# A change to a kernel

A Trainium2 kernel in raw Bass. Each change is traced through the code before it is run; then its result is given, and at the end why.

## The inputs

From the reference program:

~~~python
kernel_name = 'mk_decoder_postln_d4_seqx_r8_c3b6ec'
~~~

The reference program's inputs, by name, type and shape:

~~~text
x: float32 [8, 128, 256]
ctx_1024: float32 [8, 128, 128]
fside_BxSx2_0: float32 [8, 128, 2]
mask_BxS2_bf1: bool [8, 128]
L0_attn_Win: float32 [12320, 256]
L0_attn_Wout: float32 [256, 2048]
L0_attn_A_log: float32 [32]
L0_attn_dt_bias: float32 [32]
L0_attn_conv_w_x: float32 [32, 64, 4]
L0_attn_conv_w_b: float32 [32, 128, 4]
L0_attn_conv_w_c: float32 [32, 128, 4]
L0_xattn_Wq: float32 [256, 256]
L0_xattn_Wkv: float32 [128, 512]
L0_xattn_Wout: float32 [256, 256]
L0_xattn_bout: float32 [256]
L0_ffn_Wr: float32 [256, 8]
L0_ffn_br: float32 [8]
L0_ffn_Wd: float32 [8, 256, 16]
L0_ffn_bd: float32 [8, 16]
L0_ffn_Wu: float32 [8, 16, 256]
L0_ffn_bu: float32 [8, 256]
L1_attn_W_x: float32 [96, 256]
L1_attn_W_dt: float32 [256, 64]
L1_attn_b_dt: float32 [256]
L1_attn_A_log: float32 [256, 16]
L1_attn_D: float32 [256]
L1_xattn_Wq: float32 [256, 256]
L1_xattn_bq: float32 [256]
L1_xattn_Wk: float32 [128, 256]
L1_xattn_bk: float32 [256]
L1_xattn_Wv: float32 [128, 256]
L1_xattn_bv: float32 [256]
L1_xattn_Wkv_dca: float32 [128, 512]
L1_xattn_bkv_dca: float32 [512]
L1_xattn_qn_w: float32 [16]
L1_xattn_qn_b: float32 [16]
L1_xattn_kn_w: float32 [16]
L1_xattn_kn_b: float32 [16]
L1_xattn_kn_dca_w: float32 [16]
L1_xattn_kn_dca_b: float32 [16]
L1_xattn_Wo: float32 [256, 256]
L1_xattn_bo: float32 [256]
L1_ffn_w1: float32 [704, 256]
L1_ffn_w2: float32 [256, 704]
L1_ffn_w3: float32 [704, 256]
L2_attn_Wq: float32 [256, 256]
L2_attn_bq: float32 [256]
L2_attn_Wk: float32 [256, 256]
L2_attn_bk: float32 [256]
L2_attn_Wv: float32 [256, 256]
L2_attn_bv: float32 [256]
L2_attn_Wo: float32 [256, 256]
L2_attn_bo: float32 [256]
L2_xattn_Wq: float32 [256, 2048]
L2_xattn_Wk: float32 [128, 1024]
L2_xattn_Wv: float32 [128, 1024]
L2_xattn_Wo: float32 [2048, 256]
L2_ffn_weight: float32 [256, 256]
L2_ffn_scale: float32 [256]
L2_ffn_expert_masks: float32 [32, 256, 256]
L2_ffn_router_w: float32 [32, 256]
L3_attn_Wq: float32 [256, 256]
L3_attn_Wk: float32 [256, 256]
L3_attn_Wv: float32 [256, 256]
L3_attn_Wo: float32 [256, 256]
L3_xattn_Wq: float32 [256, 256]
L3_xattn_Wkv: float32 [128, 512]
L3_xattn_Wout: float32 [256, 256]
L3_xattn_bout: float32 [256]
L3_ffn_w_gate: float32 [704, 256]
L3_ffn_w_up: float32 [704, 256]
L3_ffn_w_down: float32 [256, 704]
L3_ffn_up_reorder_index: int32 [256]
L3_ffn_down_reorder_index: int32 [704]
~~~

## The kernel

This version passes the check below. Parts that the changes do not touch are left out, as marked.

~~~python
from collections import namedtuple
from contextlib import ExitStack
import numpy as np
import concourse.bass as bass
from concourse import mybir
F32 = mybir.dt.float32
F32R = mybir.dt.float32r
BF16 = mybir.dt.bfloat16
F16 = mybir.dt.float16
I32 = mybir.dt.int32
U16 = mybir.dt.uint16
ALU = mybir.AluOpType
ACT = mybir.ActivationFunctionType
AX = mybir.AxisListType
P = 128
B = 8
D = 256
DC = D // P
T = B * P
SSM_H = 32
# ... lines 21 to 28 left out
        self.sem = ctx.enter_context(nc.semaphore(name))
        self.base = 0
        self.here = 0
    def up(self, trips=1):
        self.here += trips
        return self.sem
    def at(self, n):
        return n + (self.base + CREDIT + 1)
# ... lines 37 to 39 left out
class Chain:
    def __init__(self, nc, ctx, name):
        self.sem = ctx.enter_context(nc.semaphore(name))
        self.n = 0
        self.loop = None
    def then(self, eng, ins):
        self.n += 1
        ins.then_inc(self.sem, 1)
        eng.wait_ge(self.sem, self.n if self.loop is None else self.loop + self.n)
    def enter(self, i, per_trip):
        self.before, self.per_trip = self.n, per_trip
        self.loop = i * per_trip
    def leave(self, trips):
        assert self.n - self.before == self.per_trip, (self.n - self.before, self.per_trip)
        self.n = self.before + trips * self.per_trip
        self.loop = None
def rows(a):
    k = a.shape[0] // P
    return a.reshape(k, P, -1).transpose(1, 0, 2).reshape(P, -1)
def tall(a):
    out = np.zeros((-(-a.shape[0] // P) * P, a.shape[1]), a.dtype)
    out[:a.shape[0]] = a
    return out
def padded(a):
# ... lines 64 to 69 stand in the diff
def column(v):
    return np.asarray(v).reshape(-1, P).T
def swap_pairs(w):
    n = w.shape[1]
    return w.reshape(w.shape[0], n // 2, 2)[:, :, ::-1].reshape(w.shape[0], n)
def pack_rope_attention(i, pre):
    wq, wkv = i[pre + "Wq"], i[pre + "Wkv"]
    wk, wv = wkv[:, :D], wkv[:, D:]
    return [("wq", rows(wq)), ("wq_swapped", rows(swap_pairs(wq))), ("wk", wk), ("wk_swapped", swap_pairs(wk)),
            ("wv", wv), ("wo", rows(i[pre + "Wout"])), ("bo", everywhere(i[pre + "bout"]))]
def pack_self_attention(i, pre, bias):
    out = [("wq", rows(i[pre + "Wq"].T)), ("wk", rows(i[pre + "Wk"].T)), ("wv", rows(i[pre + "Wv"].T)),
           ("wo", rows(i[pre + "Wo"].T))]
    if bias:
        out += [("bq", column(i[pre + "bq"])), ("bk", column(i[pre + "bk"])), ("bv", everywhere(i[pre + "bv"])),
                ("bo", everywhere(i[pre + "bo"]))]
# ... lines 86 to 88 left out
def pack(i, name):
    pre = name + "_"
    if name in ("L0_xattn", "L3_xattn"):
        return pack_rope_attention(i, pre)
    if name in ("L2_attn", "L3_attn"):
        return pack_self_attention(i, pre, name == "L2_attn")
    if name == "L0_attn":
        return [("wo", rows(i[pre + "Wout"].T)), ("w_dt", rows(i[pre + "Win"][-SSM_H:].T)), ("a_log", everywhere(i[pre + "A_log"])),
                ("dt_bias", everywhere(i[pre + "dt_bias"])),
                ("conv", np.stack([ssm_tiles(i[pre + "conv_w_x"], i[pre + "conv_w_b"], i[pre + "conv_w_c"])[h] for h in range(SSM_H // 2)], 1)
                 .reshape(P, -1))]
    if name == "L1_xattn":
        H, hd = 16, 16
        heads = lambda a: a.reshape(-1, H, 2 * hd)
        keys = lambda a: heads(a)[:, :, :hd].reshape(-1, D)
        values = lambda a: heads(a)[:, :, hd:].reshape(-1, D)
        w = np.concatenate([i[pre + "Wk"], i[pre + "Wv"]], axis=1)
        b = np.concatenate([i[pre + "bk"], i[pre + "bv"]])[None]
        w_dca, b_dca = i[pre + "Wkv_dca"], i[pre + "bkv_dca"][None]
        n = P - DCA
        none = np.zeros((1, D), b.dtype)
        by_token = lambda first, rest: np.concatenate([np.repeat(first, n, axis=0), np.repeat(rest, DCA, axis=0)])
        norm = [(k, np.tile(i[pre + k], P // hd)[:, None]) for k in ("qn_w", "qn_b", "kn_w", "kn_b", "kn_dca_w", "kn_dca_b")]
        return [("wq", rows(i[pre + "Wq"])), ("bq", everywhere(i[pre + "bq"])), ("wk", keys(w)), ("wv", values(w)),
                ("wk_dca", w_dca[:, :D]), ("wv_dca", w_dca[:, D:]), ("bk", by_token(keys(b), b_dca[:, :D])),
                ("bv", np.concatenate([by_token(values(b), none), by_token(none, b_dca[:, D:])], axis=1)),
                ("wo", rows(i[pre + "Wo"])), ("bo", everywhere(i[pre + "bo"])), *norm]
    if name == "L2_xattn":
        by_head = lambda a: a.reshape(a.shape[0], -1, P).transpose(2, 1, 0).reshape(P, -1)
        return [("wq", by_head(i[pre + "Wq"])), ("wk", by_head(i[pre + "Wk"])), ("wv", by_head(i[pre + "Wv"])), ("wo", rows(i[pre + "Wo"]))]
    if name == "L0_ffn":
# ... lines 120 to 126 stand in the diff
        return [("wx_dt", rows(wx[:, :RANK])), ("wx_bc", rows(np.concatenate([bc, bc, bc], axis=1))), ("w_dt", i[pre + "W_dt"].T),
                ("b_dt", column(i[pre + "b_dt"])), ("a_log", rows(i[pre + "A_log"])), ("d", column(i[pre + "D"]))]
    if name == "L1_ffn":
        return [("up", np.concatenate([rows(i[pre + "w1"].T), rows(i[pre + "w3"].T)], axis=1)),
                ("down", rows(tall(i[pre + "w2"].T)))]
    if name == "L2_ffn":
        return [("router", rows(i[pre + "router_w"].T)), ("weight", rows(i[pre + "weight"].T)), ("scale", everywhere(i[pre + "scale"]))]
    if name == "L3_ffn":
        return [("gate", rows(tall(i[pre + "w_gate"]))), ("up", rows(tall(i[pre + "w_up"]))), ("down", rows(i[pre + "w_down"])),
                ("count", everywhere(np.arange(HID, dtype=np.float32)))]
    return []
def ssm_tiles(x, b, c):
    n = SSM_H // 2
    x = x.reshape(n, 1, P, -1)
    b, c = b.reshape(n, 2, P, -1), c.reshape(n, 2, P, -1)
    return np.concatenate([x, b, c], axis=1).transpose(0, 2, 1, 3)
def ssm_weights(w):
    n = SSM_H // 2
    wx, wz, wb, wc, _ = np.split(w, np.cumsum([SSM_H * 64, SSM_H * 64, SSM_H * P, SSM_H * P]))
    tiles = ssm_tiles(wx, wb, wc).transpose(0, 3, 2, 1).reshape(n, D, 5 * P)
    z = wz.reshape(n, P, D).transpose(0, 2, 1)
    tiles = np.concatenate([tiles, np.zeros_like(z)], axis=2).reshape(n, DC, P, 2, 3 * P).transpose(0, 3, 2, 1, 4)
    return tiles, wz.T.reshape(DC, P, 4, 4 * P).transpose(2, 1, 0, 3)
# ... lines 150 to 181 left out
    at, out = 0, {}
# ... lines 183 to 204 left out
class Program:
    def __init__(self, nc, dram, layouts, out, ctx):
        self.nc, self.dram, self.layouts, self.out = nc, dram, layouts, out
        sb = lambda name, shape, dt=F32: ctx.enter_context(nc.sbuf_tensor(name, shape, dt))
        self.psum = ctx.enter_context(nc.psum_tensor("psum", [P, 8 * 512], F32))
        self.bank = [self.psum[:, n * 512:(n + 1) * 512] for n in range(8)]
# ... lines 211 to 225 left out
    def c(self, name):
        at, n = self.layouts["const"][0][name]
        return self.const[:, at:at + n]
    def c16(self, name):
        at, n = CONST16[name]
        return self.const16[:, at:at + n]
    def w(self, name):
        at, n = self.layouts[SUBLAYERS[self.sub]][0][name]
        return self.arena[self.sub % 2][:, at:at + n]
    def wc(self, name, chunks):
        return self.w(name).rearrange("p (k n) -> p k n", k=chunks)
# ... lines 237 to 248 left out
    def _(sync):
        for sig in p.signals.values():
            sync.sem_inc(sig.sem, CREDIT)
def load_inputs(p, x, const):
    nc, s = p.nc, p.s
    with nc.Block(no_gpsimd_drain=True) as block:
        @block.sync
        def _(sync):
            for dst, src in ((p.X[:, :, :], x), (p.const[:, :], const)):
                sync.dma_start(dst, src).then_inc(s.loaded.up(16), 16)
            n = p.layouts[SUBLAYERS[p.sub]][1]
            if n:
                sync.dma_start(p.arena[p.sub % 2][:, :n], p.dram[SUBLAYERS[p.sub]]).then_inc(s.loaded.up(16), 16)
            sync.wait_ge(s.loaded.sem, s.loaded.at(s.loaded.here - 1))
# ... lines 263 to 267 left out
            nc.vector.tensor_copy(p.c16("ident"), p.c("ident"))
# ... lines 269 to 279 left out
        def _(pe):
            for b in range(B):
                for c in range(DC):
                    ins = nc.tensor.transpose(p.bank[b // 2][:, (b % 2 * DC + c) * P:(b % 2 * DC + c + 1) * P],
                                              p.X[:, b, c * P:(c + 1) * P], p.c("ident"))
                if b % 2:
                    ins.then_inc(s.xT_psum.up(), 1)
        @block.scalar
        def _(act):
            for j in range(B // 2):
                act.wait_ge(s.xT_psum.sem, s.xT_psum.at(j))
                xT_out(nc.scalar.copy, p, j, p.bank[j])
    p.close()
def xT_out(copy, p, j, bank):
    dst = p.XT[:, :, 2 * j * P:(2 * j + 2) * P].rearrange("p c (b t) -> p b c t", b=2)
    return copy(dst, bank[:, :].rearrange("p (b c t) -> p b c t", b=2, c=DC))
def epilogue(p, O=None, y=None, bias=None, last=False):
    nc, s, bank = p.nc, p.s, p.bank
    with ExitStack() as ctx, nc.Block(no_gpsimd_drain=True) as block:
        sb = lambda name, shape, dt=F32: ctx.enter_context(nc.sbuf_tensor(f"{name}_{p.sub}", shape, dt))
        OT = sb("OT", [P, B, DC, P]) if O is not None else None
# ... lines 301 to 304 left out
        added = sb("added", [P, B, D]) if y is not None or O is not None else None
        J = B // 2
        @block.sync
        def _(sync):
            if p.weights_total is not None:
                sync.wait_ge(s.weights_loaded.sem, p.weights_total)
            if last:
                for j in range(J):
                    sync.wait_ge(s.x_ready.sem, s.x_ready.at(j))
                    sync.dma_start(p.out[:, 2 * j:2 * j + 2, :], p.X[:, 2 * j:2 * j + 2, :]).then_inc(s.stored.up(16), 16)
                sync.wait_ge(s.stored.sem, s.stored.at(s.stored.here - 1))
        @block.tensor
        def _(pe):
            for j in range(J + 1):
                if O is not None and j < J:
                    for b in (2 * j, 2 * j + 1):
                        for c in range(DC):
                            k = b % 2 * DC + c
                            ins = nc.tensor.transpose(bank[4 + j][:, k * P:(k + 1) * P], O[:, b, c * P:(c + 1) * P],
                                                      p.c("ident"))
                    ins.then_inc(s.oT_psum.up(), 1)
# ... lines 326 to 339 stand in the diff
                    pe.wait_ge(s.x_ready.sem, s.x_ready.at(j))
                    for b in (2 * j, 2 * j + 1):
                        for c in range(DC):
                            k = b % 2 * DC + c
                            ins = nc.tensor.transpose(bank[4 + j][:, k * P:(k + 1) * P], p.X[:, b, c * P:(c + 1) * P],
                                                      p.c("ident"))
                    ins.then_inc(s.xT_psum.up(), 1)
        @block.scalar
        def _(act):
            if O is not None:
                for j in range(J):
                    act.wait_ge(s.oT_psum.sem, s.oT_psum.at(j))
                    nc.scalar.copy(OT[:, 2 * j:2 * j + 2, :, :].rearrange("p b c t -> p (b c t)"), bank[4 + j][:, :]
                                   ).then_inc(s.oT_ready.up(), 1)
            for j in range(J + 2):
# ... lines 355 to 358 left out
                if j >= 2 and not last:
                    act.wait_ge(s.xT_psum.sem, s.xT_psum.at(j - 2))
                    xT_out(nc.scalar.copy, p, j - 2, bank[4 + j - 2])
# ... lines 362 to 388 left out
        def _(pool):
            if bias is not None:
                both = bias.rearrange("p (o n) -> p o n", o=1).broadcast_to([P, 2, D])
                for j in range(J):
                    nc.gpsimd.tensor_tensor(p.X[:, 2 * j:2 * j + 2, :], p.X[:, 2 * j:2 * j + 2, :], both, ALU.add
                                            ).then_inc(s.bias_added.up(), 1)
# ... lines 395 to 400 left out
        for kind, _, eng in kinds:
# ... lines 402 to 413 left out
def project(p, QT, KT, V, rope, cross, scale, biased, heads):
    nc, s, bank = p.nc, p.s, p.bank
# ... lines 416 to 424 left out
    with ExitStack() as ctx, nc.Block(no_gpsimd_drain=True) as block:
# ... lines 426 to 431 left out
        def _(pool):
            nc.gpsimd.memset(by_head[:, :, :, 0, hd], 1.0)
            nc.gpsimd.memset(V[:, :, heads * (hd + 1):], 0.0)
        @block.sync
        def _(sync):
            p.load_next(sync)
# ... lines 438 to 455 left out
        def _(act):
            for n, name, k in tiles.of("act"):
                act.wait_ge(s.tile_ready.sem, s.tile_ready.at(n))
                if name == "wv":
                    ins = nc.scalar.copy(values(k), of_head(bank[n % 8][:, :]))
                else:
                    dst = (QT if name == "wq" else KT)[:, k[0], k[1] * 512:(k[1] + 1) * 512]
                    ins = nc.scalar.mul(dst, bank[n % 8][:, :], scale if name == "wq" else 1.0)
                ins.then_inc(s.tile_out_act.up(), 1)
        @block.vector
        def _(dve):
            for n, name, k in tiles.of("dve"):
# ... lines 468 to 476 left out
                dst = (QT if name[:2] == "wq" else KT)[:, k[0], half]
# ... lines 478 to 490 left out
def attend(p, QT, KT, V, O, heads, causal=False, parts=((0, P),), beside=None):
    nc, s, bank = p.nc, p.s, p.bank
# ... lines 493 to 502 left out
    with ExitStack() as ctx, nc.Block(no_gpsimd_drain=True) as block:
        sb = lambda name, shape, dt=F32: ctx.enter_context(nc.sbuf_tensor(f"{name}_{p.sub}", shape, dt))
# ... lines 505 to 515 left out
        half = sb("half", [P, 2, D]) if np_ == 2 else None
# ... lines 517 to 521 left out
        group = lambda r: slice(32 * r, 32 * r + 32)
        @block.sync
        def _(sync):
            sync.dma_start(pick_bits[:, :], p.dram["pick"][:, (np_ - 1) * 4 * P:np_ * 4 * P]).then_inc(s.loaded.up(16), 16)
        @block.gpsimd
        def _(pool):
            nc.gpsimd.memset(pieces[:, :, :], 0.0).then_inc(s.values_spread.up(), 1)
            for b in range(B):
# ... lines 530 to 533 left out
                for c in range(DC):
                    ins = nc.gpsimd.tensor_tensor(K1[:, b % 2, c, :, :], KT[:, c:c + 1, t].broadcast_to([P, per_row, P]),
                                                  within.rearrange("p (h o) -> p h o", o=1).broadcast_to([P, per_row, P]), ALU.mult)
                    ins.then_inc(s.operands_ready.up(), 1)
# ... lines 538 to 542 left out
        def _(pe):
            def score(u, r):
                b, c0 = u // per_b, (u % per_b) * span
                if r == 0:
                    pe.wait_ge(s.operands_ready.sem, s.operands_ready.at(b * DC + c0 + span - 1))
# ... lines 548 to 560 left out
                    ins = nc.tensor.matmul(score_bank(r)[:, :], p.c16("ident"), p.c16("after_row"), start=False, stop=True)
                ins.then_inc(s.scores_ready.up(), 1)
            def turn_limits(u):
                pe.wait_ge(s.limits_ready.sem, s.limits_ready.at(u))
                nc.tensor.transpose(turned, pieces[:, u % 2, :], p.c16("ident")).then_inc(s.limitsT_psum.up(), 1)
# ... lines 566 to 577 left out
                        nc.tensor.matmul(exponents[r][:, :], p.c16("ident"), p.c16("before_row"), start=False, stop=False)
# ... lines 579 to 607 left out
                        ins = nc.tensor.transpose(turned_bank(k)[:, slot * P:(slot + 1) * P], heads_read[:, u % 2, k, slot, :], p.c("ident"))
# ... lines 609 to 635 left out
        def _(act):
            nc.scalar.preload_act_table(ACT.Exp)
            def copy_read(u):
                for k in range(np_):
# ... lines 640 to 642 left out
                    nc.scalar.copy(heads_read[:, u % 2, k, :, :].rearrange("p h q -> p (h q)"), raw_bank(k)[:, :]).then_inc(s.read_copied.up(), 1)
            for u in range(U + 2):
                if u < U:
                    act.wait_ge(s.limitsT_psum.sem, s.limitsT_psum.at(u))
                    nc.scalar.copy(piecesT[:, u % 2, :], turned).then_inc(s.limitsT_ready.up(), 1)
                if u >= 2 and np_ == 1:
                    copy_read(u - 2)
                if u < U:
# ... lines 651 to 653 left out
                    for k in range(2):
                        nc.scalar.activation(PT[:, u % 2, 2 * k:2 * k + 2, :, :].rearrange("p r h q -> p (r h q)"),
                                             p.psum[:, (2 + 2 * k) * 512:(4 + 2 * k) * 512], ACT.Exp).then_inc(s.probs_ready.up(), 1)
# ... lines 657 to 705 left out
    nc, s, bank = p.nc, p.s, p.bank
    with ExitStack() as ctx, nc.Block(no_gpsimd_drain=True) as block:
        sb = lambda name, shape, dt=F32: ctx.enter_context(nc.sbuf_tensor(name, shape, dt))
# ... lines 709 to 712 left out
        def _(sync):
            sync.dma_start(position[:, :], pos).then_inc(s.loaded.up(16), 16)
            sync.dma_start(p.ctxT[:, :], ctxT).then_inc(s.weights_loaded.up(16), 16)
            sync.wait_ge(s.weights_loaded.sem, s.weights_loaded.at(15))
        @block.tensor
        def _(pe):
            pe.wait_ge(s.loaded.sem, s.loaded.at(15))
            for half in range(2):
                ins = nc.tensor.matmul(bank[half][:, :], p.c("angle")[0:2, :], position[:, half * 512:(half + 1) * 512],
                                       start=True, stop=True)
            ins.then_inc(s.tile_ready.up(), 1)
# ... lines 724 to 737 left out
        def _(act):
            act.wait_ge(s.x_ready.sem, s.x_ready.at(0))
            nc.scalar.activation(p.sin[:, :], angle[:, :], ACT.Sin)
            nc.scalar.activation(p.cos[:, :], turns[:, :], ACT.Sin, bias=p.tiny[:, 2:3], scale=-1.0)
    p.close()
def attention_sublayer(p, heads, rope=False, cross=False, biased=False, causal=False):
    nc = p.nc
    with ExitStack() as ctx:
        sb = lambda name, shape, dt=F32: ctx.enter_context(nc.sbuf_tensor(f"{name}_{p.sub}", shape, dt))
        QT, KT, V = sb("QT", [P, DC, T]), sb("KT", [P, DC, T]), sb("V", [P, B, D + heads + 32])
        O = sb("O", [P, B, D])
# ... lines 749 to 751 left out
def two_part_attention(p):
    nc, s, bank = p.nc, p.s, p.bank
    H, hd = 16, 16
    n_main = P - DCA
    with ExitStack() as ctx:
        sb = lambda name, shape, dt=F32: ctx.enter_context(nc.sbuf_tensor(f"{name}_{p.sub}", shape, dt))
        QT, KT, V = sb("QT", [P, DC, T]), sb("KT", [P, DC, T]), sb("V", [P, B, 2 * (D + H) + 32])
        O = sb("O", [P, B, D])
        ternary = p.ternary
        with ExitStack() as inner:
# ... lines 762 to 771 left out
            with nc.Block(no_gpsimd_drain=True) as block:
                @block.sync
                def _(sync):
                    p.load_next(sync)
                @block.gpsimd
                def _(pool):
# ... lines 778 to 784 left out
                    nc.gpsimd.tensor_copy(token(ctx_dca)[:, :, n_main:], token(p.ctxT)[:, :, n_main:]
                                          ).then_inc(s.operands_ready.up(), 1)
                @block.tensor
                def _(pe):
                    wq = p.wc("wq", DC)
                    for n, (kind, k) in enumerate(tiles):
                        if n >= 8:
                            pe.wait_ge(s.tile_out_dve.sem, s.tile_out_dve.at(n - 8))
                        if kind == "k" and k == 0:
                            pe.wait_ge(s.operands_ready.sem, s.operands_ready.at(0))
                        for b in ((k,) if kind == "v" else (2 * k, 2 * k + 1)):
                            t = slice(b * P, (b + 1) * P)
                            dst = bank[n % 8][:, b % 2 * D:(b % 2 + 1) * D]
# ... lines 798 to 824 left out
            with nc.Block(no_gpsimd_drain=True) as block:
                @block.vector
                def _(dve):
# ... lines 828 to 849 left out
                    for j in range(B // 2):
                        dve.wait_ge(s.xT_psum.sem, s.xT_psum.at(B // 2 + j))
                        dst, src = transposed(1, j)
# ... lines 853 to 857 left out
                def _(act):
# ... lines 859 to 868 left out
                    for j in range(B // 2):
                        act.wait_ge(s.xT_psum.sem, s.xT_psum.at(j))
                        dst, src = transposed(0, j)
# ... lines 872 to 883 left out
                                ins = nc.tensor.transpose(bank[n][:, at * P:(at + 1) * P], raw[k][:, b, c * P:(c + 1) * P], p.c("ident"))
# ... lines 885 to 888 left out
def grouped_attention(p):
    nc, s, bank = p.nc, p.s, p.bank
    H, KV = 16, 8
    G = H // 4
    N = B * G
    with ExitStack() as ctx:
        sb = lambda name, shape, dt=F32: ctx.enter_context(nc.sbuf_tensor(name, shape, dt))
# ... lines 896 to 909 left out
        OT = sb("OT_g", [P, 2, 4, P])
# ... lines 911 to 916 left out
        wo = p.wc("wo", H)
# ... lines 918 to 922 left out
        with nc.Block(no_gpsimd_drain=True) as block:
            @block.sync
            def _(sync):
                sync.dma_start(mask_u8[:, :], p.dram["mask_columns"]).then_inc(s.loaded.up(16), 16)
                sync.dma_start(row_u8[:, :], p.dram["mask_row"]).then_inc(s.loaded.up(16), 16)
                sync.dma_start(values[:, :, :], p.dram["ctx_rows"]).then_inc(s.loaded.up(16), 16)
            @block.gpsimd
            def _(pool):
                pool.wait_ge(s.loaded.sem, s.loaded.at(47))
                p.pool_chain.then(pool, nc.gpsimd.tensor_copy(mask[:, :], mask_u8[:, :]))
                nc.gpsimd.tensor_scalar(neg_row[:, :], row_u8[:, :], 1.0, -NEG, ALU.subtract, ALU.mult).then_inc(s.masked_ready.up(), 1)
                nc.gpsimd.tensor_tensor(values[:, :, :], values[:, :, :], mask[:, :].rearrange("p (b o) -> p b o", o=1).broadcast_to([P, B, P]), ALU.mult
                                        ).then_inc(s.operands_ready.up(), 1)
            @block.tensor
            def _(pe):
# ... lines 938 to 944 left out
                pe.wait_ge(s.operands_ready.sem, s.operands_ready.at(0))
# ... lines 946 to 954 left out
            def _(act):
                nc.scalar.copy(XT_hi[:, :, :], p.XT[:, :, :]).then_inc(s.x_ready.up(), 1)
                for j in range(H // 2):
                    act.wait_ge(s.tile_ready.sem, s.tile_ready.at(j))
                    nc.scalar.activation(M[:, 0, 2 * j:2 * j + 2, :, :].rearrange("p h c n -> p (h c n)"), bank[j][:, :], ACT.Copy, scale=scale
                                         ).then_inc(s.tile_out_act.up(), 1)
                for j in range(0, H // 2, 2):
                    act.wait_ge(s.tile_ready.sem, s.tile_ready.at(H // 2 + j))
                    nc.scalar.copy(onward[:, 2 * j:2 * j + 2, :].rearrange("p h n -> p (h n)"), bank[j][:, :])
# ... lines 964 to 976 left out
        with nc.Block(no_gpsimd_drain=True) as block:
            @block.sync
            def _(sync):
                p.load_next(sync)
                for n, (at, cols, _, _, _) in enumerate(fp8.jobs):
                    if n >= 2:
                        sync.wait_ge(s.wq_ready.sem, s.wq_ready.at(n - 2))
                    sync.dma_start(stage[:, n % 2, :cols], p.dram["L3_ffn"][:, at:at + cols]).then_inc(staged[n % 2].up(16), 16)
# ... lines 985 to 1014 left out
                        ins = nc.tensor.transpose(psumT[n % 2][:, h * P:(h + 1) * P], probs[:, n % 2, h, :], p.c("ident"))
# ... lines 1016 to 1044 left out
            def _(act):
                nc.scalar.preload_act_table(ACT.Exp)
                for n in range(N + 3):
# ... lines 1048 to 1055 left out
                    if n >= 3:
# ... lines 1057 to 1059 left out
                        nc.scalar.copy(OT[:, (n - 3) % 2, :, :].rearrange("p h t -> p (h t)"), psumO[(n - 3) % 2][:, :]).then_inc(s.oT_ready.up(), 1)
# ... lines 1061 to 1111 left out
        sb = lambda name, shape, dt=F32: ctx.enter_context(p.nc.sbuf_tensor(name, shape, dt))
        where = p.layouts["L3_ffn"][0]
        self.jobs, self.at, total = [], [], 0
        for which, name in enumerate(("gate", "up", "down")):
# ... lines 1116 to 1128 left out
    then = lambda ins: p.dve_chain.then(dve, ins)
# ... lines 1130 to 1135 left out
def quantise_x(p, dve, fp8, xq, xtop, xby, xback, v, big, inv):
    nc = p.nc
    then = lambda ins: p.dve_chain.then(dve, ins)
# ... lines 1139 to 1146 left out
    for lo in (0, 4):
# ... lines 1148 to 1151 left out
        dst = xq[:, rows_, :].rearrange("p b n -> p (b n)")
# ... lines 1153 to 1159 left out
        sb = lambda name, shape, dt=F32: ctx.enter_context(p.nc.sbuf_tensor(name, shape, dt))
# ... lines 1161 to 1165 left out
        of = lambda name: p.arena[sub % 2][:, p.layouts["L1_ffn"][0][name][0]:sum(p.layouts["L1_ffn"][0][name])]
# ... lines 1167 to 1173 left out
        then = lambda ins: self.p.dve_chain.then(dve, ins)
# ... lines 1175 to 1180 left out
def fp8_weights(p, up16, down16, spread, then_x):
    nc, s, bank = p.nc, p.s, p.bank
    jobs, top = p.fp8.jobs, p.fp8.top
    with ExitStack() as ctx, nc.Block(no_gpsimd_drain=True) as block:
        sb = lambda name, shape, dt=F32: ctx.enter_context(nc.sbuf_tensor(name, shape, dt))
        diag = sb("diag", [P, len(jobs), P])
        index = sb("index", [P, HC], I32)
# ... lines 1188 to 1192 left out
        def _(sync):
            sync.dma_start(index[:, :], p.dram["down_index"]).then_inc(s.loaded.up(16), 16)
        @block.vector
        def _(dve):
            then = lambda ins: p.dve_chain.then(dve, ins)
            for n, (_, _, K, _, _) in enumerate(jobs):
                nc.vector.tensor_scalar(diag[:K, n, :], p.c("ident")[:K, :], top[:K, n:n + 1], None, ALU.mult).then_inc(s.wq_ready.up(), 1)
            dve.wait_ge(s.loaded.sem, s.loaded.at(15))
            then(nc.vector.tensor_copy(indexf[:, :], index[:, :]))
            for c in range(HC):
                ins = nc.vector.tensor_scalar(perm[:KH[c], c, :], p.w("count")[:KH[c], :], indexf[:KH[c], c:c + 1], None, ALU.is_equal)
            ins.then_inc(s.operands_ready.up(), 1)
            then_x(dve)
        @block.tensor
        def _(pe):
# ... lines 1208 to 1213 left out
                    ins = nc.tensor.transpose(wide(n % 2)[:m, k * P:k * P + K], p.fp8.of(n)[:, k * P:k * P + m], p.c16("ident")[:K, :K])
                ins.then_inc(s.wT_psum.up(), 1)
            pe.wait_ge(s.wT_ready.sem, s.wT_ready.at(len(jobs) - 1))
            pe.wait_ge(s.operands_ready.sem, s.operands_ready.at(0))
# ... lines 1218 to 1240 left out
    nc, s, bank = p.nc, p.s, p.bank
    with ExitStack() as ctx:
        sb = lambda name, shape, dt=F32: ctx.enter_context(nc.sbuf_tensor(f"{name}_{p.sub}", shape, dt))
# ... lines 1244 to 1253 left out
        up = sb("up", [P, 2, HID])
# ... lines 1255 to 1270 left out
                def _(sync):
                    p.load_next(sync)
                @block.vector
                def _(dve):
                    then_x(dve)
# ... lines 1276 to 1304 left out
                            ins = nc.tensor.transpose(wide(6 + r)[:KH[c], c * P:(c + 1) * P], hq[:, r, c * P:c * P + KH[c]], p.c16("ident"))
# ... lines 1306 to 1389 left out
def state_space(p):
    nc, s, bank = p.nc, p.s, p.bank
    PAIRS, TILES, TAPS = SSM_H // 2, 5, 4
    weights_here = (s.weights0, s.weights1)
    with ExitStack() as ctx:
        sb = lambda name, shape, dt=F32: ctx.enter_context(nc.sbuf_tensor("ssm_" + name, shape, dt))
        gated = sb("gated", [P, PAIRS, T])
        at = p.layouts[SUBLAYERS[p.sub + 1]][1]
# ... lines 1398 to 1405 left out
        with ExitStack() as inner:
# ... lines 1407 to 1431 left out
            with ExitStack() as first, nc.Block(no_gpsimd_drain=True) as block:
# ... lines 1433 to 1437 left out
                def _(sync):
                    for g in range(4):
                        landed = s.loaded if g == 0 else s.weights0
                        sync.dma_start(z_raw[g].rearrange("p (c n) -> p c n", c=DC), p.dram["ssm_z"][g]).then_inc(landed.up(16), 16)
                    p.load_next(sync)
# ... lines 1443 to 1487 left out
                def _(act):
                    nc.scalar.copy(XT_hi[:, :, :], p.XT[:, :, :]).then_inc(s.x_ready.up(), 1)
                    nc.scalar.activation(a[:, :], p.w("a_log"), ACT.Exp).then_inc(s.exp_ready.up(), 1)
                    act.wait_ge(s.loaded.sem, s.loaded.at(15))
                    nc.scalar.copy(z_split[0][0][:, :], z_raw[0]).then_inc(s.hq_ready.up(), 1)
# ... lines 1493 to 1500 left out
                def _(dve):
# ... lines 1502 to 1520 left out
                    R = SSM_H
# ... lines 1522 to 1542 left out
            with nc.Block(no_gpsimd_drain=True) as block:
# ... lines 1544 to 1593 left out
                def _(pe):
# ... lines 1595 to 1598 left out
                    def step(m, r, has_a, has_b, has_next, trips):
# ... lines 1600 to 1608 left out
                        def decay_sums(pair_m, g):
                            half, head = g // 2, g % 2
                            R = 3 * SSM_H
                            to = decay_bank(g)
                            pick = lambda sign: third[:R, sign, bass.ds(pair_m * 2 + head, 1)].broadcast_to([R, P])
                            nc.tensor.matmul(to[:, :], p.c16("ident"), p.c16("before_row"), start=True, stop=False)
# ... lines 1615 to 1638 left out
                                ins = nc.tensor.transpose(bank[6 + half][:, b % 4 * P:(b % 4 + 1) * P], xs[:, b * P:(b + 1) * P], p.c("ident"))
# ... lines 1640 to 1676 left out
                def _(act):
                    def step(m, r, has_a, has_b, has_next, trips):
# ... lines 1679 to 1683 left out
                        def silu(m, r, tile):
# ... lines 1685 to 1687 left out
                            dst = xs[:, :] if tile == 0 else bc[r][tile - 1][:, :]
                            nc.scalar.activation(dst, conv[:, (r + tile) % 2, :], ACT.Silu).then_inc(s.conv_silu.up(trips), 1)
# ... lines 1690 to 1713 left out
                        if has_b:
                            act.wait_ge(s.y_part.sem, s.y_part.at(m * 4 + -1))
                            act.wait_ge(s.gated_ready.sem, s.gated_ready.at(m + -2))
                            nc.scalar.copy(y_copy[:, :], p.psum[:, 4 * 512:6 * 512]).then_inc(s.y_copied.up(trips), 1)
                            act.wait_ge(s.squares_summed.sem, s.squares_summed.at(m + -2))
                            nc.scalar.activation(square[:, :], p.psum[:, 4 * 512:6 * 512], ACT.Square).then_inc(s.square_ready.up(trips), 1)
# ... lines 1720 to 1784 left out
        zeros = sb("zeros", [P, 512], BF16)
        wo = p.wc("wo", PAIRS)
        turned = lambda n: p.psum[:, (4 + 2 * (n % 2)) * 512:(6 + 2 * (n % 2)) * 512]
        with nc.Block(no_gpsimd_drain=True) as block:
            @block.gpsimd
            def _(pool):
                two = p.c("ones").rearrange("p (o n) -> p o n", o=1).broadcast_to([P, 2, P])
                halves = lambda a: a.rearrange("p (o n) -> p o n", o=2)
                for n in range(PAIRS):
                    if n >= 2:
                        pool.wait_ge(s.pv_done.sem, s.pv_done.at(n - 2))
                    p.pool_chain.then(pool, nc.gpsimd.tensor_tensor(halves(wo_part[0][:, n % 2, :]), halves(wo[:, n, :]), two, ALU.mult))
                    nc.gpsimd.tensor_tensor(wo_part[1][:, n % 2, :], wo[:, n, :], wo_part[0][:, n % 2, :].bitcast(F32), ALU.subtract
                                            ).then_inc(s.split_ready.up(), 1)
            @block.vector
            def _(dve):
                then = lambda ins: p.dve_chain.then(dve, ins)
                nc.vector.memset(zeros[:, :], 0.0).then_inc(s.added.up(), 1)
# ... lines 1803 to 1806 left out
                def scale(n):
                    if n >= 2:
                        dve.wait_ge(s.oT_psum.sem, s.oT_psum.at(n - 2))
                    nc.vector.tensor_tensor(
                        scaled[:, n % 2, :].rearrange("p (k n) -> p k n", n=64), gated[:, n, :].rearrange("p (k n) -> p k n", n=64),
                        squares[:, n, :].rearrange("p (k o) -> p k o", o=1).broadcast_to([P, 2 * B, 64]), ALU.mult).then_inc(s.scaled_ready.up(), 1)
# ... lines 1813 to 1829 left out
                        nc.tensor.matmul(bank[b // 2][:, at:at + P], p.XT[:, c, b * P:(b + 1) * P], p.c("ident"), start=(at == 0), stop=False)
# ... lines 1831 to 1835 left out
                        ins = nc.tensor.transpose(turned(n)[:, b * P:(b + 1) * P], scaled[:, n % 2, b * P:(b + 1) * P], p.c("ident"))
# ... lines 1837 to 1850 left out
                    ins = nc.tensor.matmul(bank[j][:, :], p.c16("ident"), zeros[:, :], start=False, stop=True)
                ins.then_inc(s.y_ready.up(), 1)
            @block.scalar
            def _(act):
                act.wait_ge(s.moments_ready.sem, s.moments_ready.at(0))
                nc.scalar.activation(squares[:, :, :], squares[:, :, :], ACT.Sqrt).then_inc(s.deviation_ready.up(), 1)
                for n in range(PAIRS):
                    act.wait_ge(s.oT_psum.sem, s.oT_psum.at(n))
                    if n >= 2:
                        act.wait_ge(s.pv_done.sem, s.pv_done.at(n - 2))
                    nc.scalar.copy(scaledT[0][:, n % 2, :, :].rearrange("p b t -> p (b t)"), turned(n)).then_inc(s.oT_ready.up(), 1)
                act.wait_ge(s.y_ready.sem, s.y_ready.at(0))
                nc.scalar.copy(p.X[:, :, :].rearrange("p b n -> p (b n)"), p.psum[:, 0:4 * 512])
        p.close()
        epilogue(p, last=p.last)
def low_rank_experts(p):
    nc, s, bank = p.nc, p.s, p.bank
    E, R, K = 8, 16, 2
    BONUS = 3.0 * (1.0 - 1 / 625)
    with ExitStack() as ctx:
        sb = lambda name, shape, dt=F32: ctx.enter_context(nc.sbuf_tensor(name, shape, dt))
        logits = sb("logits", [P, B, E])
        gates = sb("gates", [P, B, E])
        small = sb("gate_small", [P, B])
        above = sb("above", [P, B, E, E])
        same = sb("same", [P, B, E, E])
# ... lines 1877 to 1887 stand in the diff
            @block.tensor
            def _(pe):
                for b in range(B):
                    for c in range(DC):
                        ins = nc.tensor.matmul(bank[0][:, b * E:(b + 1) * E], p.XT[:, c, b * P:(b + 1) * P], wr[:, c, :],
                                               start=(c == 0), stop=(c == DC - 1))
                ins.then_inc(s.tile_ready.up(), 1)
                for b in range(B):
                    for c in range(DC):
                        ins = nc.tensor.matmul(bank[1 + b // 4][:, b % 4 * P:(b % 4 + 1) * P], p.XT[:, c, b * P:(b + 1) * P], wd[:, c, :],
# ... lines 1898 to 1905 stand in the diff
                    ins = nc.tensor.transpose(bank[5 + b // 4][:, b % 4 * P:(b % 4 + 1) * P], h[:, b, :], p.c("ident"))
                ins.then_inc(s.hT_psum.up(), 1)
            @block.scalar
            def _(act):
# ... lines 1910 to 1916 stand in the diff
            def _(dve):
                then = lambda ins: p.dve_chain.then(dve, ins)
                dve.wait_ge(s.tile_ready.sem, s.tile_ready.at(0))
                then(nc.vector.tensor_tensor(logits[:, :, :], bank[0][:, :B * E].rearrange("p (b e) -> p b e", b=B),
                                             row("br").broadcast_to([P, B, E]), ALU.add))
                then(nc.vector.tensor_scalar(logits[:, :, :], logits[:, :, :], BONUS, None, ALU.add))
                then(nc.vector.tensor_reduce(small[:, :], logits[:, :, :], AX.X, ALU.max))
                nc.vector.tensor_tensor(logits[:, :, :], logits[:, :, :], over_last(small[:, :]), ALU.subtract
                                        ).then_inc(s.dt_ready.up(), 1)
                dve.wait_ge(s.exp_ready.sem, s.exp_ready.at(0))
# ... lines 1927 to 1938 stand in the diff
                then(nc.vector.tensor_reduce(rank[:, :, :], same[:, :, :, :], AX.X, ALU.add))
# ... lines 1940 to 1958 stand in the diff
    E = 32
    mask_loaded = (s.mask_loaded0, s.mask_loaded1, s.mask_loaded2, s.mask_loaded3)
    with ExitStack() as ctx:
        sb = lambda name, shape, dt=F32: ctx.enter_context(nc.sbuf_tensor(name, shape, dt))
        x16 = sb("x16", [P, 2, DC, T], F16)
        ternary = sb("ternary", [P, DC * D], F16)
        gates = sb("gates32", [P, E, B])
        acc = sb("acc32", [P, B, D])
        mask = sb("expert_mask", [P, 4, DC * D])
        expert = sb("expert", [P, 2, DC, D], F16)
        gate = sb("gate_now", [P, 2, B])
        over_last = lambda a: a.rearrange("p (b o) -> p b o", o=1).broadcast_to([P, B, E])
        with ExitStack() as inner, nc.Block(no_gpsimd_drain=True) as block:
            sb2 = lambda name, shape, dt=F32: inner.enter_context(nc.sbuf_tensor(name, shape, dt))
            logits = sb2("logits32", [P, B, E])
            probs = sb2("probs32", [P, B, E])
# ... lines 1975 to 1977 left out
            router = p.wc("router", DC)
            @block.sync
            def _(sync):
                p.load_next(sync)
            @block.tensor
            def _(pe):
                for b in range(B):
                    for c in range(DC):
                        ins = nc.tensor.matmul(bank[0][:, b * E:(b + 1) * E], p.XT[:, c, b * P:(b + 1) * P], router[:, c, :],
                                               start=(c == 0), stop=(c == DC - 1))
                ins.then_inc(s.tile_ready.up(), 1)
            @block.scalar
            def _(act):
                act.wait_ge(s.dt_ready.sem, s.dt_ready.at(0))
                nc.scalar.activation(probs[:, :, :], logits[:, :, :], ACT.Exp).then_inc(s.exp_ready.up(), 1)
            @block.vector
            def _(dve):
# ... lines 1995 to 1998 left out
                nc.vector.tensor_tensor(logits[:, :, :], scores, over_last(top[:, :]), ALU.subtract).then_inc(s.dt_ready.up(), 1)
# ... lines 2000 to 2020 left out
            def _(sync):
                with sync.Fori(0, trips) as i:
                    for r in range(4):
                        sync.wait_ge(s.expert_ready.sem, s.expert_ready.at(i * 4 + (r - 4)))
                        sync.dma_start(mask[:, r, :], p.dram["expert_masks"][bass.ds(i * 4 + r, 1), :, :, :].rearrange(
                            "o p c n -> (o p) (c n)")).then_inc(mask_loaded[r].up(16 * trips), 16)
# ... lines 2027 to 2051 left out
            def _(dve):
                with dve.Fori(0, trips) as i:
                    for r in range(4):
                        e = i * 4 + r
                        for b in range(B):
                            dve.wait_ge(s.product_ready.sem, s.product_ready.at(e * B + b))
                            dve.wait_ge(s.product_taken.sem, s.product_taken.at(e * B + (b - B)))
                            nc.vector.scalar_tensor_tensor(acc[:, b, :], bank[b][:, :D], gate[:, r % 2, b:b + 1], acc[:, b, :],
                                                           ALU.mult, ALU.add).then_inc(s.product_taken.up(trips), 1)
# ... lines 2061 to 2063 left out
            def _(dve):
                scale = p.w("scale").rearrange("p (o n) -> p o n", o=1).broadcast_to([P, B, D])
                p.dve_chain.then(dve, nc.vector.tensor_tensor(acc[:, :, :], acc[:, :, :], scale, ALU.mult))
                nc.vector.tensor_tensor(p.X[:, :, :], p.X[:, :, :], acc[:, :, :], ALU.add)
        p.close()
        epilogue(p, last=p.last)
def selective_scan(p):
    nc, s, bank = p.nc, p.s, p.bank
    with ExitStack() as ctx:
        sb = lambda name, shape, dt=F32: ctx.enter_context(nc.sbuf_tensor(name, shape, dt))
# ... lines 2074 to 2087 left out
        with ExitStack() as inner, nc.Block(no_gpsimd_drain=True) as block:
# ... lines 2089 to 2092 left out
            def _(sync):
                p.load_next(sync)
# ... lines 2095 to 2114 left out
                        nc.tensor.matmul(bank[2 * c + half][:, :], p.c("ident"), read[:, 0, c, cols(half)], start=True, stop=False)
            @block.gpsimd
            def _(pool):
                nc.gpsimd.tensor_copy(selector[:, :, :], p.c("third")[:96, :2 * NS].rearrange("p (n o) -> p n o", o=1).broadcast_to([96, 2 * NS, P])
                                      )
                nc.gpsimd.tensor_tensor(read[:, 0, :, :], p.XT[:, :, :], p.w("d").rearrange("p (c o) -> p c o", o=1).broadcast_to([P, DC, T]),
                                        ALU.mult).then_inc(s.selector_ready.up(), 1)
            @block.scalar
            def _(act):
                then = lambda ins: p.act_chain.then(act, ins)
                act.wait_ge(s.tile_ready.sem, s.tile_ready.at(0))
                nc.scalar.copy(dt_in[:, :], p.psum[:RANK, 0:T]).then_inc(s.dt_ready.up(), 1)
                then(nc.scalar.activation(a[:, :, :].rearrange("p c n -> p (c n)"), p.w("a_log"), ACT.Exp))
                then(nc.scalar.mul(a[:, :, :], a[:, :, :], -1.0))
                softplus_act(p, act, state[:, :, :])
                nc.scalar.preload_act_table(ACT.Exp)
# ... lines 2131 to 2151 left out
        with nc.Block(no_gpsimd_drain=True) as block:
            trips = NS // 2
            @block.gpsimd
            def _(pool):
                with pool.Fori(0, trips) as i:
                    for r in range(2):
                        n = i * 2 + r
                        for c in range(DC):
                            if c == 0:
                                pool.wait_ge(s.b_ready.sem, s.b_ready.at(n))
                            pool.wait_ge(s.state_ready.sem, s.state_ready.at(n * 2 + (c - 2)))
                            nc.gpsimd.tensor_tensor(fed[:, c, :], dtx[:, c, :], b_all[:, r, :], ALU.mult).then_inc(s.input_ready.up(trips), 1)
# ... lines 2164 to 2178 left out
                            ins = nc.tensor.matmul(bank[2 * c + half][:, :], p.c("ident"), read[:, r, c, cols(half)], start=False, stop=False)
# ... lines 2180 to 2193 left out
                        ins = nc.tensor.matmul(bank[2 * c + half][:, :], p.c("ident"), p.XT[:, c, cols(half)], start=False, stop=True)
                ins.then_inc(s.y_ready.up(), 1)
            @block.scalar
            def _(act):
                with act.Fori(0, trips) as i:
                    for r in range(2):
# ... lines 2200 to 2202 left out
                        nc.scalar.copy(b_all[:, r, :], p.psum[:, 4 * 512:6 * 512]).then_inc(s.b_ready.up(trips), 1)
# ... lines 2204 to 2231 left out
            def _(pe):
                for b in range(B):
                    for c in range(DC):
                        k = b % 2 * DC + c
                        ins = nc.tensor.transpose(bank[b // 2][:, k * P:(k + 1) * P], xy[:, c, b * P:(b + 1) * P], p.c("ident"))
                    if b % 2:
                        ins.then_inc(s.xT_psum.up(), 1)
            @block.scalar
            def _(act):
                for j in range(B // 2):
                    act.wait_ge(s.xT_psum.sem, s.xT_psum.at(j))
                    nc.scalar.copy(p.X[:, 2 * j:2 * j + 2, :].rearrange("p b n -> p (b n)"), bank[j][:, :])
# ... lines 2244 to 2260 left out
    then = lambda ins: p.dve_chain.then(dve, ins)
# ... lines 2262 to 2316 left out
~~~

## The check

Each version is built for the chip and then run in the instruction-level simulator with its race detector on. The run must end, and the outputs must be finite and agree with the reference within bounds. A version can fail by a data race, a semaphore race, a deadlock, NaN or inf, wrong values, a read of memory that it has not written, or a refusal by the build. The simulator fills memory that was never written with NaN and refuses most reads of bytes that still belong to an earlier tile.

## Change 1, to the kernel above

~~~diff
--- before.py
+++ after.py
@@ -64,6 +64,8 @@
     out = np.zeros((P, a.shape[1]), a.dtype)
     out[:a.shape[0]] = a
     return out
+def four_rows(a):
+    return np.concatenate([np.concatenate([a, np.zeros((32 - len(a), a.shape[1]), a.dtype)])] * 4)
 def everywhere(v):
     v = np.asarray(v).reshape(1, -1)
     return np.broadcast_to(v, (P, v.shape[1]))
@@ -120,7 +122,7 @@
         E, _, R = i[pre + "Wd"].shape
         return [("wr", rows(i[pre + "Wr"])), ("br", everywhere(i[pre + "br"])),
                 ("wd", rows(i[pre + "Wd"].transpose(1, 0, 2).reshape(D, E * R))), ("bd", everywhere(i[pre + "bd"])),
-                ("wu", i[pre + "Wu"].reshape(E * R, D)), ("bu", i[pre + "bu"])]
+                ("wu", i[pre + "Wu"].reshape(E * R, D)), ("bu", four_rows(i[pre + "bu"]))]
     if name == "L1_attn":
         wx = i[pre + "W_x"].T
         bc = wx[:, RANK:]
@@ -326,14 +328,13 @@
                 if j and (O is not None or y is not None):
                     if O is not None:
                         pe.wait_ge(s.oT_ready.sem, s.oT_ready.at(j - 1))
-                    for b in (2 * j - 2, 2 * j - 1):
-                        dst = bank[j - 1][:, b % 2 * D:(b % 2 + 1) * D]
-                        if y is not None:
-                            ins = y(b, dst)
-                        else:
-                            wo = p.wc("wo", DC)
+                    if y is not None:
+                        ins = y(j - 1, bank[j - 1])
+                    else:
+                        wo = p.wc("wo", DC)
+                        for b in (2 * j - 2, 2 * j - 1):
                             for c in range(DC):
-                                ins = nc.tensor.matmul(dst, OT[:, b, c, :], wo[:, c, :], start=(c == 0), stop=(c == DC - 1))
+                                ins = nc.tensor.matmul(bank[j - 1][:, b % 2 * D:(b % 2 + 1) * D], OT[:, b, c, :], wo[:, c, :], start=(c == 0), stop=(c == DC - 1))
                     ins.then_inc(s.y_ready.up(), 1)
             if not last:
                 for j in range(J):
@@ -1877,11 +1878,15 @@
         rank = sb("rank", [P, B, E])
         h = sb("h_experts", [P, B, E * R])
         hT = sb("hT_experts", [P, B, P])
-        gatesT = sb("gatesT", [E, T])
+        spaced = sb("gates_spaced", [P, B, 32])
+        gatesT = sb("gatesT", [P, 2, P])
         wr, wd = p.wc("wr", DC), p.wc("wd", DC)
         over_last = lambda a: a.rearrange("p (b o) -> p b o", o=1).broadcast_to([P, B, E])
         row = lambda name: p.w(name).rearrange("p (o n) -> p o n", o=1)
         with nc.Block(no_gpsimd_drain=True) as block:
+            @block.gpsimd
+            def _(pool):
+                nc.gpsimd.memset(spaced[:, :, :], 0.0).then_inc(s.operands_ready.up(), 1)
             @block.sync
             def _(sync):
                 p.load_next(sync)
@@ -1898,8 +1903,9 @@
                                                start=(c == 0), stop=(c == DC - 1))
                 ins.then_inc(s.tile_ready.up(), 1)
                 pe.wait_ge(s.gates_ready.sem, s.gates_ready.at(0))
-                for b in range(B):
-                    ins = nc.tensor.transpose(bank[3 + b // 4][:E, b % 4 * P:(b % 4 + 1) * P], gates[:, b, :], p.c("ident"))
+                for half in range(2):
+                    ins = nc.tensor.transpose(bank[3][:, half * P:(half + 1) * P], spaced[:, 4 * half:4 * half + 4, :].rearrange("p b e -> p (b e)"),
+                                              p.c("ident"))
                 ins.then_inc(s.hT_psum.up(), 1)
                 pe.wait_ge(s.h_ready.sem, s.h_ready.at(0))
                 for b in range(B):
@@ -1910,7 +1916,7 @@
                 act.wait_ge(s.dt_ready.sem, s.dt_ready.at(0))
                 nc.scalar.activation(gates[:, :, :], logits[:, :, :], ACT.Exp).then_inc(s.exp_ready.up(), 1)
                 act.wait_ge(s.hT_psum.sem, s.hT_psum.at(0))
-                nc.scalar.copy(gatesT[:, :], p.psum[:E, 3 * 512:5 * 512])
+                nc.scalar.copy(gatesT[:, :, :].rearrange("p h t -> p (h t)"), bank[3][:, :2 * P])
                 act.wait_ge(s.hT_psum.sem, s.hT_psum.at(1))
                 nc.scalar.copy(hT[:, :, :].rearrange("p b t -> p (b t)"), p.psum[:, 5 * 512:7 * 512])
             @block.vector
@@ -1927,12 +1933,10 @@
                 then(nc.vector.tensor_reduce(small[:, :], gates[:, :, :], AX.X, ALU.add))
                 then(nc.vector.reciprocal(small[:, :], small[:, :]))
                 then(nc.vector.tensor_tensor(gates[:, :, :], gates[:, :, :], over_last(small[:, :]), ALU.mult))
-                for b in range(B):
-                    other = gates[:, b, :].rearrange("p (o e) -> p o e", o=1).broadcast_to([P, E, E])
-                    own = gates[:, b, :].rearrange("p (e o) -> p e o", o=1).broadcast_to([P, E, E])
-                    nc.vector.tensor_tensor(above[:, b, :, :], other, own, ALU.is_gt)
-                    ins = nc.vector.tensor_tensor(same[:, b, :, :], other, own, ALU.is_equal)
-                then(ins)
+                other = gates[:, :, :].rearrange("p b (o e) -> p b o e", o=1).broadcast_to([P, B, E, E])
+                own = gates[:, :, :].rearrange("p b (e o) -> p b e o", o=1).broadcast_to([P, B, E, E])
+                nc.vector.tensor_tensor(above[:, :, :, :], other, own, ALU.is_gt)
+                then(nc.vector.tensor_tensor(same[:, :, :, :], other, own, ALU.is_equal))
                 flat = lambda a: a[:, :, :, :].rearrange("p b e f -> p b (e f)")
                 then(nc.vector.tensor_tensor(flat(same), flat(same), p.c("earlier8").rearrange("p (o n) -> p o n", o=1).broadcast_to([P, B, E * E]), ALU.mult))
                 then(nc.vector.tensor_tensor(flat(same), flat(same), flat(above), ALU.add))
@@ -1940,19 +1944,25 @@
                 then(nc.vector.scalar_tensor_tensor(gates[:, :, :], rank[:, :, :], float(K), gates[:, :, :], ALU.is_lt, ALU.mult))
                 then(nc.vector.tensor_reduce(small[:, :], gates[:, :, :], AX.X, ALU.add))
                 then(nc.vector.reciprocal(small[:, :], small[:, :]))
-                nc.vector.tensor_tensor(gates[:, :, :], gates[:, :, :], over_last(small[:, :]), ALU.mult
+                dve.wait_ge(s.operands_ready.sem, s.operands_ready.at(0))
+                nc.vector.tensor_tensor(spaced[:, :, :E], gates[:, :, :], over_last(small[:, :]), ALU.mult
                                         ).then_inc(s.gates_ready.up(), 1)
                 dve.wait_ge(s.tile_ready.sem, s.tile_ready.at(1))
                 dve.wait_ge(s.gates_ready.sem, s.gates_ready.at(0))
                 then(nc.vector.tensor_tensor(h[:, :, :], p.psum[:, 512:3 * 512].rearrange("p (b n) -> p b n", b=B),
                                              row("bd").broadcast_to([P, B, E * R]), ALU.add))
-                he = h[:, :, :].rearrange("p b (e r) -> p (b e) r", e=E)
-                nc.vector.scalar_tensor_tensor(he, he, 0.0, gates[:, :, :].rearrange("p b (e o) -> p (b e) o", o=1)
-                                               .broadcast_to([P, B * E, R]), ALU.max, ALU.mult).then_inc(s.h_ready.up(), 1)
+                he = h[:, :, :].rearrange("p b (e r) -> p b e r", e=E)
+                weight_of_row = spaced[:, :, :E].rearrange("p b (e o) -> p b e o", o=1)
+                nc.vector.scalar_tensor_tensor(he, he, 0.0, weight_of_row.broadcast_to([P, B, E, R]), ALU.max, ALU.mult).then_inc(s.h_ready.up(), 1)
         p.close()
-        def y(b, dst):
-            nc.tensor.matmul(dst, hT[:, b, :], p.w("wu"), start=True, stop=False)
-            return nc.tensor.matmul(dst, gatesT[:, b * P:(b + 1) * P], p.w("bu")[:E, :], start=False, stop=True)
+        def y(j, bank):
+            for k in range(2):
+                nc.tensor.matmul(bank[:, k * D:(k + 1) * D], hT[:, 2 * j + k, :], p.w("wu"), start=True, stop=False)
+            for k in range(2):
+                half, q = divmod(2 * j + k, 4)
+                group = slice(32 * q, 32 * q + 32)
+                ins = nc.tensor.matmul(bank[:, k * D:(k + 1) * D], gatesT[group, half, :], p.w("bu")[group, :], start=False, stop=True)
+            return ins
         epilogue(p, y=y, last=p.last)
 def masked_experts(p):
     nc, s, bank = p.nc, p.s, p.bank
~~~

### Trace

1. The hunks, in order.
   - `four_rows(a)`: new host helper. It pads to 32 rows and stacks four copies.
   - `pack`, L0_ffn: `bu` becomes `four_rows(...)`.
   - `epilogue`, tensor engine: `y(b, dst)` per row block becomes `y(j - 1, bank[j - 1])` per pair. The `wo` path is re-nested. `y_ready` is untouched.
   - `low_rank_experts`, buffers: `gatesT [E, T]` goes; `spaced [P, B, 32]` and `gatesT [P, 2, P]` come. A GpSimd memset raises `operands_ready`.
   - Tensor engine: eight transposes into banks 3 and 4 become two into bank 3.
   - Scalar engine: the copy now reads `bank[3][:, :2 * P]`.
   - Vector engine: the per-`b` comparisons become two whole ones. The final gates go to `spaced[:, :, :E]` after a wait, and `he` and its weights become 4-D views.
   - `y`: two `wu` matmuls, then two `bu` matmuls on 32-row groups.

2. `four_rows` takes `i[pre + "bu"]`. With E = 8 and D = 256 this is [8, 256]. Each copy becomes [32, 256] with 24 zero rows, and four copies make [128, 256]. Rows 32q to 32q+7 hold `bu` and the rest hold zero. `p.w("bu")` returns all 128 partitions at D columns, so `p.w("bu")[group, :]` reads packed bytes for q = 0..3. Closed.

3. In the epilogue with `y` given and `O` None, j runs 0..4. At j = 0 nothing is produced. At j = 1, `y(0, bank[0])` runs; at j = 2, `y(1, bank[1])`; at j = 4, `y(3, bank[3])`. Each is followed by one `ins.then_inc(s.y_ready.up(), 1)`, which makes four as before. `ins` is the last `bu` matmul, and the Trainium skill says that matmuls complete in program order, so the increment covers the pair. In the `wo` branch each b still runs c = 0 with start and c = 1 with stop before the next b starts. That is the earlier order, and its destination expression has the same columns.

4. Who writes `spaced`? GpSimd clears all [P, 8, 32] and raises `operands_ready` to index 0. The vector engine executes `dve.wait_ge(s.operands_ready.sem, s.operands_ready.at(0))` before writing columns :E, so the two writes are ordered. The tensor engine waits on `gates_ready.at(0)`, raised by that vector write, before transposing. The memset is therefore ordered with the transpose through the vector engine. Columns 8..31 read as 0, not NaN. Closed for SBUF contents and for this semaphore: one increment, one wait, no loop.

5. The transposes: for half = 0 the input is `spaced[:, 0:4, :]` viewed as [128, 128], and row 32q + e of the output is gate e of block q. Columns 0..127 of bank 3 hold half 0, and 128..255 hold half 1. The scalar copy takes exactly 256 columns, after `hT_psum.at(0)`. `gatesT[32q:32q+32, half, :]` is then the gate matrix of block 4*half+q. For block 6, `divmod(6, 4)` gives half 1, q 2, rows 64..95. The mapping is right. The copy finishes in the block before the epilogue's matmuls. Bank 4 is no longer written or read by this step.

6. Vector views. `other` is [P, 8, 8, 8] with steps 8, 0, 1, and `own` has steps 8, 1, 0. `same` and `above` are [P, B, E, E], so shapes agree. `above` and `same` are written back to back with only the second passed to `then`. Vector completion order: the first is followed by a later instruction on the same strictly FIFO queue, and the chain wait is on that later one. The replaced code chained only its last comparison too, and the reader of `above` comes after another chained operation. Operands with three free dimensions are the one legality question. The skill's page on vector operands names `s3s3d3_tt` as three 3-D patterns, and its SBUF page speaks of a 4-D tensor layout. The scalar copy in `xT_out` has three free dimensions, though on another engine. `he` merges b and e in memory, while `weight_of_row` has steps 32, 1, 0 and cannot. Three free dimensions beside the partition plausibly fit; a small doubt about the build stays.

7. The gates that `h` is multiplied with now come from `spaced[:, :, :E]`, which the same engine wrote. `dve.wait_ge(s.gates_ready.sem, s.gates_ready.at(0))` precedes that read. The same values as before are read. Closed.

8. Space: `spaced` takes 1024 bytes per partition, `gatesT` 1024, and the old `gatesT` reserved 4096. The total falls.

9. Now `y(0, bank[0])`, instruction by instruction. All outputs cover 128 partitions, hence all four quadrants.
   - `wu`, k = 0, `start=True`: columns 0..255 receive hT[0].T @ wu, and their bits are set.
   - `wu`, k = 1, `start=True`: columns 256..511 of the same 2 KiB bank.
   - `bu`, k = 0, `start=False`: columns 0..255.
   - `bu`, k = 1, `start=False`: columns 256..511.

   Does the second start disturb the first half? The skill's PSUM page says a first matmul clears the written bits of the whole bank in the quadrants it writes, whichever bytes it writes, and that data stay. After the second `wu`, bits of columns 0..255 are clear and bits of 256..511 are set.

10. Third instruction: a matmul without the first flag overwrites where the bit is clear. Columns 0..255 become gates[0].T-weighted `bu` alone, and the `wu` product is lost. Fourth: bits of 256..511 are set, so block 1 gets the full sum. The removed code finished `wu` and `bu` of one b before starting the next b, so the second start cleared bits that nobody needed any more.

11. The middle call `y(1, bank[1])` does the same: block 2 loses its expert output and block 3 keeps it. The last, `y(3, bank[3])`, loses block 6. So blocks 0, 2, 4 and 6, half of all tokens, miss the whole low-rank up projection. The result stays finite, because only `bu` times gates remains. It is added into the residual and normalised, and it reaches every later sublayer.

12. A second hazard in the same lines: the `bu` matmuls of k = 0 and k = 1 use row groups q and q + 1 (0 and 1, then 2 and 3) and write one bank across the same quadrants, with no wait between. The skill's PSUM page says two writes from different row tiles of one tiling mode into one bank and quadrant raise a collision on the chip. Do the printed lines order them? Only the queue does, and in-order completion does not stop concurrent tiles. Whether the check's race detector flags this between two instructions of one engine is not shown. If it does, it would report before the comparison.

13. Weighing. On the chip the cleared bits are certain on every schedule and give finite, clearly wrong values in half the tokens. The row-tile collision is real on the chip but may be invisible to the check. Operand dimensions are a lesser doubt. The forecast is wrong values, with a bank conflict as the next most likely report.

Verdict before the run: it gives wrong values (chance of passing: 4 in 100).

### Result

The version was refused by the build.

~~~text
AssertionError: scalar_tensor_tensor: in1 lowers to [[256, 128], [32, 8], [1, 8], [0, 16]], which has 3 free dimensions of more than one element; the compiler back end takes at most two besides the partition dimension (contiguous dimensions merge: slice or rearrange the operand so that they do, or issue one scalar_tensor_tensor per outer index) (the compiler back end: "ScalarTensorTensor instruction requires 2D or 3D inputs")
  line 2324, in kernel: build(nc, dram, layouts, out, list(range(12)))
  line 2304, in build: SUB[name](p)
  line 1922, in low_rank_experts: @block.vector
  line 1956, in _: nc.vector.scalar_tensor_tensor(he, he, 0.0, weight_of_row.broadcast_to([P, B, E, R]), ALU.max, ALU.mult).then_inc(s.h_ready.up(), 1)
~~~

## Trying a fix

The build refuses `in1` of the `scalar_tensor_tensor` at line 1956. Of `[[256, 128], [32, 8], [1, 8], [0, 16]]`, the first pair is the partitions of `spaced`, 8 blocks of 32 floats; the rest are B, E and the broadcast R. Eight gates occupy only 8 of each 32 columns, so b and e cannot merge, as they did in packed `gates`. `weight_of_row` brings this in. The repair must give each call two free dimensions, so it issues one call per block and keeps `spaced`. No other printed `scalar_tensor_tensor` has this slip. Steps 9 and 10 hold too: in `y`, the second `start=True` clears the first half's written bits before its `bu` matmul, so with both starts kept each block must finish its sum first. This also puts a full-height `wu` matmul between the two `bu` row groups.

~~~diff
--- before.py
+++ after.py
@@ -1952,12 +1952,13 @@
                 then(nc.vector.tensor_tensor(h[:, :, :], p.psum[:, 512:3 * 512].rearrange("p (b n) -> p b n", b=B),
                                              row("bd").broadcast_to([P, B, E * R]), ALU.add))
-                he = h[:, :, :].rearrange("p b (e r) -> p b e r", e=E)
-                weight_of_row = spaced[:, :, :E].rearrange("p b (e o) -> p b e o", o=1)
-                nc.vector.scalar_tensor_tensor(he, he, 0.0, weight_of_row.broadcast_to([P, B, E, R]), ALU.max, ALU.mult).then_inc(s.h_ready.up(), 1)
+                for b in range(B):
+                    he = h[:, b, :].rearrange("p (e r) -> p e r", e=E)
+                    weight_of_row = spaced[:, b, :E].rearrange("p (e o) -> p e o", o=1)
+                    ins = nc.vector.scalar_tensor_tensor(he, he, 0.0, weight_of_row.broadcast_to([P, E, R]), ALU.max, ALU.mult)
+                ins.then_inc(s.h_ready.up(), 1)
         p.close()
         def y(j, bank):
             for k in range(2):
                 nc.tensor.matmul(bank[:, k * D:(k + 1) * D], hT[:, 2 * j + k, :], p.w("wu"), start=True, stop=False)
-            for k in range(2):
                 half, q = divmod(2 * j + k, 4)
                 group = slice(32 * q, 32 * q + 32)
~~~

Each call now has `in1` steps 1 and 0 over 8 and 16, two free dimensions. The eight calls touch disjoint blocks, and the last raises `h_ready` once, so its count is unchanged. In `y`, a block's `bu` matmul follows its own `wu` while the bits are set, and the second start clears only bits no longer needed. The remaining risks are the three free dimensions of the comparisons and the 32-row groups; neither was refused before line 1956, but the groups are built later. A pass is likely. Chance of passing: 86 in 100.

The patched version failed with a data race.

~~~text
PsumBankConflict: PSUM bank conflict (core 0): PE WRITE(psum) and the earlier PE WRITE(psum) both use PSUM bank 0, partitions 0-31, and nothing orders them: the earlier instruction is PE instruction #3610 and engine PE is only synchronized with PE instructions through #3608. PSUM collision: two Tensor Engine matmuls from different row tiles (stationary operands at SBUF partitions 0 and 32, tiling mode 32x128) write the same PSUM bank quadrant (partitions 0-127 and 0-127) without ordering. The PE array runs different row tiles of one tiling mode concurrently; on trn2 this is NRT error 1004 (PSUM_COLLISION) at 4 or more fp32 columns per matmul and silently wrong sums at 1-2 columns. Order the two with a semaphore wait, or put them on different banks. (neuron-cc's scheduler fences such pairs, in a pass concourse does not run; Tile serializes the accesses to each PSUM bank.)
[cut]
~~~

### A second try, on top of the first

The refusal is gone, and a fault that it hid, raised in step 12, now shows: the first patch fell short in expecting the full-height `wu` matmul to order the `bu` pair. The message, cut at its end, names two PE writes to bank 0 in tiling mode 32x128, from stationary partitions 0 and 32. They are the `bu` matmuls of `y(0, bank[0])`: `divmod(2 * j + k, 4)` gives q 0 and q 1, while both outputs cover all 128 partitions of one bank. No wait or drain separates them. Later pairs repeat this with groups 2 and 3, or 0 and 1. A wait would serve, but placing blocks so that a pair shares group j, and halves are k, removes the conflict itself. Block b must then occupy slot `b % 2 * 4 + b // 2` of `spaced`.

~~~diff
--- before.py
+++ after.py
@@ -1946,6 +1946,9 @@
                 then(nc.vector.reciprocal(small[:, :], small[:, :]))
                 dve.wait_ge(s.operands_ready.sem, s.operands_ready.at(0))
-                nc.vector.tensor_tensor(spaced[:, :, :E], gates[:, :, :], over_last(small[:, :]), ALU.mult
-                                        ).then_inc(s.gates_ready.up(), 1)
+                for half in range(2):
+                    total = small[:, :].rearrange("p (q h o) -> p q h o", h=2, o=1)[:, :, half, :].broadcast_to([P, B // 2, E])
+                    gate = gates[:, :, :].rearrange("p (q h) e -> p q h e", h=2)[:, :, half, :]
+                    ins = nc.vector.tensor_tensor(spaced[:, 4 * half:4 * half + 4, :E], gate, total, ALU.mult)
+                ins.then_inc(s.gates_ready.up(), 1)
                 dve.wait_ge(s.tile_ready.sem, s.tile_ready.at(1))
                 dve.wait_ge(s.gates_ready.sem, s.gates_ready.at(0))
@@ -1954,5 +1957,5 @@
                 for b in range(B):
                     he = h[:, b, :].rearrange("p (e r) -> p e r", e=E)
-                    weight_of_row = spaced[:, b, :E].rearrange("p (e o) -> p e o", o=1)
+                    weight_of_row = spaced[:, b % 2 * 4 + b // 2, :E].rearrange("p (e o) -> p e o", o=1)
                     ins = nc.vector.scalar_tensor_tensor(he, he, 0.0, weight_of_row.broadcast_to([P, E, R]), ALU.max, ALU.mult)
                 ins.then_inc(s.h_ready.up(), 1)
@@ -1961,7 +1964,6 @@
             for k in range(2):
                 nc.tensor.matmul(bank[:, k * D:(k + 1) * D], hT[:, 2 * j + k, :], p.w("wu"), start=True, stop=False)
-                half, q = divmod(2 * j + k, 4)
-                group = slice(32 * q, 32 * q + 32)
-                ins = nc.tensor.matmul(bank[:, k * D:(k + 1) * D], gatesT[group, half, :], p.w("bu")[group, :], start=False, stop=True)
+                group = slice(32 * j, 32 * j + 32)
+                ins = nc.tensor.matmul(bank[:, k * D:(k + 1) * D], gatesT[group, k, :], p.w("bu")[group, :], start=False, stop=True)
             return ins
         epilogue(p, y=y, last=p.last)
~~~

Slots 0 to 3 take blocks 0, 2, 4, 6 and slots 4 to 7 the odd ones. After the unchanged transposes, block 2j + k lies in rows 32j onward of half k, as `y` now reads. Bank j sees only row group j; other groups write other banks. Both gate writes precede the single `gates_ready` increment in Vector queue order. The strided views are the remaining risk, with numerical error or another hidden refusal less likely. Chance of passing: 88 in 100.

The patched version passed the check.

The pass confirms that the views are legal and that one row group per bank ends the conflict; it was not run on a chip. No run tested the `wu` order alone. "Bank j sees only row group j" holds for the `bu` matmuls only: `hT[:, 2 * j + k, :]` spans all partitions. The patch cures the faults, giving up the single gated multiply, the single write of `spaced` and the two-`wu`-first order.

## Why change 1 failed

The message gives the rule: `scalar_tensor_tensor` takes at most two free dimensions after merging. Packed `gates` protected the old line, since block and gate merged there.

The second fault rests on the skill's PSUM page: two TensorE writes from different row tiles of one tiling mode into one bank and quadrant collide unless ordered. The old `bu` matmuls all read `gatesT` from partition 0, so they shared one row tile.

On a chip. The build refuses this version, so no program exists and nothing reaches a chip.

The trace in hindsight. Step 6 went wrong. It found that `weight_of_row` "has steps 32, 1, 0 and cannot" merge, then concluded that three free dimensions "plausibly fit". It leaned on an address format, a `tensor_tensor` layout name and a scalar-engine copy, none of which speaks for `scalar_tensor_tensor`. The removed lines were a clue: they merged block and gate as `"p b (e o) -> p (b e) o"` for this very instruction, and the change undid that merge because the padding to 32 made it impossible.

Step 12 holds. The first try's run showed that the check does report two row tiles of one engine in one bank, which the step had left open. A `wu` matmul between them did not satisfy it.

Steps 9 to 11 describe a fault that no run met, because the first try already changed the order. The patched version finishes each block's sum before the next start. Step 13 ranked both faults above the build, which is met first.

To carry over. When a change moves or reshapes an operand of `scalar_tensor_tensor`, for instance into a padded buffer, write out its steps after merging and count the free dimensions against that instruction's own limit of two. A shape that `tensor_tensor` accepts does not settle it. When matmuls are placed in different row tiles, also check that unordered ones from different tiles of one tiling mode never write the same bank and quadrant.
